# A change to a kernel

A Trainium2 kernel in raw Bass. Each change is traced through the code before it is run; then its result is given, and at the end why.

## The inputs

From the reference program:

~~~python
kernel_name = 'mk_prb_d1_jaxref_r8_a93fec'
_drawn_inputs = setup_inputs
def setup_inputs(seed: int=0):
    np.random.seed(seed)
    _w = jnp.asarray
    def _L0_attn_setup():
        import jax, jax.numpy as jnp
        import numpy as np
        import math
        FEATURE_DIM = 128
        NUM_HEADS = 16
        HEAD_SIZE = FEATURE_DIM // NUM_HEADS
        key = jax.random.key(seed)
        ks = jax.random.split(key, 5)
        B, T, C = (4, 256, FEATURE_DIM)
        scale = 1.0 / math.sqrt(C)
        x = jax.random.normal(ks[0], (B, T, C), dtype=jnp.float32)
        W_qkv = jax.random.uniform(ks[1], (3 * C, C), jnp.float32, -scale, scale)
        b_qkv = jax.random.uniform(ks[2], (3 * C,), jnp.float32, -scale, scale)
        W_out = jax.random.uniform(ks[3], (C, C), jnp.float32, -scale, scale)
        b_out = jax.random.uniform(ks[4], (C,), jnp.float32, -scale, scale)
        return {'x': x, 'W_qkv': W_qkv, 'b_qkv': b_qkv, 'W_out': W_out, 'b_out': b_out}
    _L0_attn_in = _L0_attn_setup()
    def _L0_ffn_setup():
        import jax, jax.numpy as jnp
        import numpy as np
        BLOCK = 16
        _GRID = jnp.array([0.0, 0.5, 1.0, 1.5, 2.0, 3.0, 4.0, 6.0], dtype=jnp.float32)
        _MID = jnp.array([0.25, 0.75, 1.25, 1.75, 2.5, 3.5, 5.0], dtype=jnp.float32)
        def fp4_quant_dequant(x):
            shape = x.shape
            xb = x.reshape(shape[:-1] + (shape[-1] // BLOCK, BLOCK))
            scale = jnp.max(jnp.abs(xb), axis=-1, keepdims=True) / 6.0
            scale = jnp.maximum(scale, jnp.float32(1e-12))
            xn = xb / scale
            idx = jnp.searchsorted(_MID, jnp.abs(xn))
            q = _GRID[idx] * jnp.sign(xn) * scale
            return q.reshape(shape)
        def fp4_linear(x, w):
            xq = fp4_quant_dequant(x)
            wq = fp4_quant_dequant(w)
            return jnp.einsum('bsk,nk->bsn', xq, wq)
        key = jax.random.key(seed)
        k1, k2, k3, k4 = jax.random.split(key, 4)
        H, I = (128, 352)
        x = jax.random.normal(k1, (4, 512, H), dtype=jnp.float32)
        w_gate = jax.random.normal(k2, (I, H), dtype=jnp.float32) * 0.02
        w_up = jax.random.normal(k3, (I, H), dtype=jnp.float32) * 0.02
        w_down = jax.random.normal(k4, (H, I), dtype=jnp.float32) * 0.02
        return {'x': x, 'w_gate': w_gate, 'w_up': w_up, 'w_down': w_down}
    _L0_ffn_in = _L0_ffn_setup()
    _d = {'L0_attn_x': _L0_attn_in['x'], 'L0_attn_W_qkv': _L0_attn_in['W_qkv'], 'L0_attn_b_qkv': _L0_attn_in['b_qkv'], 'L0_attn_W_out': _L0_attn_in['W_out'], 'L0_attn_b_out': _L0_attn_in['b_out'], 'L0_ffn_w_gate': _L0_ffn_in['w_gate'], 'L0_ffn_w_up': _L0_ffn_in['w_up'], 'L0_ffn_w_down': _L0_ffn_in['w_down']}
    _x0 = _d['L0_attn_x']
    _d['L0_attn_x'] = jax.random.normal(jax.random.fold_in(jax.random.key(seed), 1), (4, 1024, 128), dtype=_x0.dtype)
    del _x0
    return _d
def setup_inputs(seed=0):
    import zlib
    import numpy as np
    out = dict(_drawn_inputs(seed))
    spreads = {}
    factors = {'L0_attn_W_qkv': 3.095,
     'L0_ffn_w_gate': 5.652,
     'L0_ffn_w_up': 5.494,
     'L0_ffn_w_down': 5.517,
     'L0_attn_b_qkv': 3.08}
    for name, (base, spread) in spreads.items():
        noise = np.random.default_rng([zlib.crc32(name.encode()), seed]).standard_normal(out[name].shape)
        drawn = base * np.exp(spread * noise) if base else spread * noise
        out[name] = jnp.asarray(drawn.astype(out[name].dtype))
    for name, factor in factors.items():
        out[name] = (out[name] * factor).astype(out[name].dtype)
    return out
~~~

## The kernel

This version passes the check below. Parts that the changes do not touch are left out, as marked.

~~~python
from contextlib import ExitStack
import concourse.bass as bass
from concourse import mybir
F32 = mybir.dt.float32
BF16 = mybir.dt.bfloat16
I32 = mybir.dt.int32
ALU = mybir.AluOpType
ACT = mybir.ActivationFunctionType
AX_X = mybir.AxisListType.X
P = 128
B, T, C = 4, 1024, 128
H, HS = 16, 8
FF = 352
BLOCK = 16
TILES = B * T // P
BT = T // P
CT = 4
CW = CT * P
CHUNKS = TILES // CT
HG = 4
GB = H // HG
GROUPS = B * GB
FT = [(0, 128), (128, 128), (256, 96)]
EPS = 1e-5
SCALE = HS ** -0.5
QPART = [0, 0, 1, 1, 0, 2]
KPART = [0, 1, 0, 1, 2, 0]
NPAIR = len(QPART)
KROWS = NPAIR * HS
MROWS = 3
QROWS = KROWS + 2 * MROWS
HALF_Q = 16
STEPS = 2 * BT
LEAD = 12
PSLOTS = 4
STACK_DMAS = 4
QSTEPS = 9
HSTEPS = 6
def wait(eng, sem, value):
    if not (isinstance(value, int) and value <= 0):
        eng.wait_ge(sem, value)
def build(nc, x, wqkv, bqk_in, bv_in, wout, bout, wgate, wup, wdown, out):
    x_t = x.rearrange("b (n p) c -> p (b n) c", p=P)
    out_t = out.rearrange("b (n p) c -> p (b n) c", p=P)
    stacks_dram = nc.dram_tensor("stacks_dram", (2, 2, 2 * GROUPS, QROWS, 2 * CW), BF16).ap()
    o_dram = nc.dram_tensor("o_dram", (GROUPS, P, T), F32).ap()
    rden_dram = nc.dram_tensor("rden_dram", (GROUPS, HG, T), F32).ap()
    rowmax_dram = nc.dram_tensor("rowmax_dram", (2, MROWS, 32, P), BF16).ap()
    with ExitStack() as ctx:
        def sb(name, shape, dt):
            return ctx.enter_context(nc.sbuf_tensor(name, shape, dt))
        def sem(name):
            return ctx.enter_context(nc.semaphore(name))
        bank = [ctx.enter_context(nc.psum_tensor(f"bank{i}", [P, 512], F32)) for i in range(2)]
        mxbank = [ctx.enter_context(nc.psum_tensor(f"mxbank{i}", [P, 1024], F32)) for i in range(2)]
        obank = [ctx.enter_context(nc.psum_tensor(f"obank{i}", [P, 512], F32)) for i in range(2)]
        ident = sb("ident", [P, P], F32)
        probs = sb("probs", [P, PSLOTS, HG, 512], F32)
        late = sb("late", [P, 2, B, T], F32)
        oT, rdenT = late[:, 0, :, :], late[:, 1, :, :]
        rooms = {"probs": [probs[:, :, :, :].rearrange("p a b t -> p (a b t)"), 0],
                 "late": [late[:, :, :, :].rearrange("p a b t -> p (a b t)"), 0]}
        def carve(of, n, m):
            room = rooms[of]
            at = room[1]
            room[1] += n * m
            assert room[1] <= room[0].shape[1]
            return room[0][:, at:at + n * m].rearrange("p (n m) -> p n m", n=n)
# ... lines 69 to 75 left out
        wqkvT = sb("wqkvT", [P, 3, P], F32)
# ... lines 77 to 80 left out
        WN = 6 * P + FF
# ... lines 82 to 88 left out
        xnT = carve("late", 2, CW)
        xqT = carve("late", 2, CW)
        qk_f = carve("late", 2, CW)
        qk_r = carve("late", 2, CW)
        qk_p = sb("qk_p", [P, 2, 2, 3, CW], BF16)
        silu = carve("probs", CT, FF)
        up = carve("probs", CT, FF)
# ... lines 96 to 103 left out
        kst = sb("kst", [P, 2, 2, 2, 2, 512], BF16)
        minus_ones = sb("minus_ones", [MROWS, 2 * T], BF16)
        v_g = sb("v_g", [P, 2, BT, HG, 32], F32)
# ... lines 107 to 111 left out
        o_e = sb("o_e", [P, 2, 512], F32)
        den = sb("den", [P, 2, HG * T // P], F32)
        rden = sb("rden", [P, 2, HG * T // P], F32)
        res = sb("res", [P, 2, CT, P], F32)
# ... lines 116 to 125 left out
        part1, rem1, part2, part3 = sem("part1"), sem("rem1"), sem("part2"), sem("part3")
        parts_out = [sem(f"parts_out{half}") for half in range(2)]
        gate_up_psum, gate_up_evac, h_ready, hq_ready = sem("gate_up_psum"), sem("gate_up_evac"), sem("h_ready"), sem("hq_ready")
# ... lines 129 to 135 left out
        score_psum, probs_ready, pv_done, o_evac, vg_ready = sem("score_psum"), sem("probs_ready"), sem("pv_done"), sem("o_evac"), sem("vg_ready")
        o_out, den_in, rden_ready, rden_out = sem("o_out"), sem("den_in"), sem("rden_ready"), sem("rden_out")
        oT_in, att_ready, proj_psum = [sem(f"oT_in{b}") for b in range(B)], sem("att_ready"), sem("proj_psum")
        out_ready, out_done = sem("out_ready"), [sem(f"out_done{half}") for half in range(2)]
        def blocks(ap):
            return ap.rearrange("p (n k) -> p n k", k=BLOCK)
        class Steps:
            def __init__(self, dve, base):
                self.dve, self.count = dve, base
            def __call__(self, ins):
                ins.then_inc(quant_step, 1)
                self.count = self.count + 1
                self.dve.wait_ge(quant_step, self.count)
        def block_scales(step, src, n, scales, done):
            am, sc, r0, rs = (scales[:, i, 0:n] for i in range(4))
            step(nc.vector.tensor_reduce(am, blocks(src), AX_X, ALU.max, apply_absolute_value=True))
            step(nc.vector.tensor_scalar(sc, am, 1.0 / 6.0, 1e-12, ALU.mult, ALU.max))
            step(nc.vector.reciprocal(r0, sc))
            last = nc.vector.tensor_scalar(rs, r0, 1.0 - 2.0 ** -23, None, ALU.mult)
            if done is None:
                step(last)
            else:
                last.then_inc(done, 1)
        def times_scale(engine, dst, src, scale, n):
            return engine.tensor_tensor(blocks(dst), blocks(src), scale.unsqueeze(2).to_broadcast([P, n, BLOCK]), ALU.mult)
        def round_scaled(step, a, b, done):
            step(nc.vector.tensor_scalar(b.bitcast(I32), a.bitcast(I32), 0x7F800000, None, ALU.bitwise_and))
            step(nc.vector.tensor_scalar(b, b, 1.0, 1.5 * 2.0 ** 22, ALU.max, ALU.mult))
            step(nc.vector.tensor_tensor(a, a, b, ALU.add))
            last = nc.vector.tensor_tensor(a, a, b, ALU.subtract)
            if done is None:
                step(last)
            else:
                last.then_inc(done, 1)
        def quantise(step, src, dst, n, tmp, scales, done):
            a, b = tmp[:, 0, 0:n * BLOCK], tmp[:, 1, 0:n * BLOCK]
            block_scales(step, src, n, scales, None)
            step(times_scale(nc.vector, a, src, scales[:, 3, 0:n], n))
            round_scaled(step, a, b, None)
            times_scale(nc.vector, dst, a, scales[:, 1, 0:n], n).then_inc(done, 1)
        HB = CT * FF // BLOCK
        def flat_h(half):
            return h[:, half, :, :].rearrange("p n f -> p (n f)")
        block = ctx.enter_context(nc.Block())
        @block.sync
        def _(sp):
            for i in range(4):
                rows = slice(i * TILES // 4, (i + 1) * TILES // 4)
                sp.dma_start(x_all[:, rows, :], x_t[:, rows, :]).then_inc(x_in[i // 2], 16)
            sp.dma_start(wqkvT[:, :, :], wqkv).then_inc(b_in, 16)
            sp.dma_start(woutT[:, :], wout).then_inc(b_in, 16)
            sp.dma_start(bqk[:, :], bqk_in).then_inc(b_in, 16)
# ... lines 188 to 190 left out
            for i, w in enumerate((wgate, wup)):
                for j, (f0, rows) in enumerate(FT):
                    at = (3 * i + j) * P
                    sp.dma_start(w_nat[0:rows, at:at + P], w[f0:f0 + rows, :]).then_inc(w_in, 16)
            sp.dma_start(w_nat[:, 6 * P:WN], wdown).then_inc(w_in, 16)
            sp.wait_ge(init_ok, 1)
            for par in range(2):
                for p in range(2):
                    row = KROWS + MROWS * p
                    sp.dma_start(kst[row:row + MROWS, par, p, :, :, :], minus_ones[:, :]).then_inc(ones_in, 16)
            for half in range(2):
                sp.dma_start(stacks_dram[0, half, 0:2 * GROUPS:2, KROWS:QROWS, :],
                             kst[64:64 + GROUPS * 3, 0, :, half, :, :]).then_inc(zeros_out, 16)
            def store_parts(b, half):
                c = b * 2 + half
                for qk, order in enumerate((QPART, KPART)):
                    sp.wait_ge(part3, c * 2 + qk + 1)
                    for j, part in enumerate(order):
                        dst = stacks_dram[qk, half, bass.ds(b * (2 * GB), 2 * GB), HS * j:HS * (j + 1), :]
                        sp.dma_start(dst, qk_p[:, half, qk, part, :]).then_inc(parts_out[half], 16)
            with sp.Fori(0, B) as b:
                for half in range(2):
# ... lines 213 to 215 left out
            def load_stacks(G, par):
                for p in range(2):
                    sp.dma_start(kst[64 * p:64 * p + KROWS, par, p, :, :, :],
                                 stacks_dram[1, :, G * 2 + p, 0:KROWS, :].rearrange("h r t -> r h t")).then_inc(stacks_in, 16)
                for p, rows in ((0, QROWS), (1, KROWS)):
                    sp.dma_start(qst[64 * p:64 * p + rows, par, :, :, :],
                                 stacks_dram[0, :, G * 2 + p, 0:rows, :].rearrange("h r t -> r h t")).then_inc(stacks_in, 16)
            def max_rows(G, half, par):
                u = G * 2 + half
                sp.wait_ge(mrow_ready, u + 1)
                for j in range(MROWS):
                    dst = rowmax_dram[half, j, :, :].rearrange("n (a t) -> a n t", a=4)
                    sp.dma_start(dst, mrow[:, half, j, :]).then_inc(mrow_out, 16)
                sp.wait_ge(mrow_out, (u + 1) * (MROWS * 16))
                src = rowmax_dram[half, :, 0:HALF_Q, :].rearrange("j (p n) t -> p j (n t)", p=2)
                sp.dma_start(qst[KROWS:QROWS, par, half, :, :], src).then_inc(qrow_in, 16)
            def store_sums(G, half):
                sp.wait_ge(o_evac, G * 2 + half + 1)
                sp.dma_start(o_dram[G, :, half * 512:(half + 1) * 512], o_e[:, half, :]).then_inc(o_out, 16)
            def flat(dram, G):
                return dram[G, :, :].rearrange("h (a t) -> (h a) t", t=HG * T // P)
            def load_dens(G, par):
                wait(sp, o_out, (G + 1) * 32)
                src = o_dram[G, HS:P:32, :].rearrange("h (a t) -> h a t", t=HG * T // P)
                sp.dma_start(den[:, par, :], src).then_inc(den_in, 16)
            def store_rdens(G, par):
                sp.wait_ge(rden_ready, G + 1)
                sp.dma_start(flat(rden_dram, G), rden[:, par, :]).then_inc(rden_out, 16)
            def load_batch(b):
                src = o_dram[b * GB:(b + 1) * GB, :, :].rearrange("g (k r) t -> (g k) r t", r=32)[:, 0:HS, :]
                sp.dma_start(oT[:, b, :], src).then_inc(oT_in[b], 16)
                rd = rden_dram[b * GB:(b + 1) * GB, :, :].rearrange("g h t -> (g h) t")
                sp.dma_start(rdenT[:, b, :], rd.unsqueeze(1).to_broadcast([H, HS, T])).then_inc(oT_in[b], 16)
            def group(G, par, first, last):
                if not last:
                    wait(sp, score_psum, G * (STEPS * HG))
                    load_stacks(G + 1, 1 - par)
                if not first:
                    store_sums(G - 1, 1)
                max_rows(G, 1, par)
                if not first:
                    load_dens(G - 1, 1 - par)
                if last:
                    for b in range(B - 1):
                        load_batch(b)
                store_sums(G, 0)
                if not first:
                    store_rdens(G - 1, 1 - par)
                if not last:
                    max_rows(G + 1, 0, 1 - par)
# ... lines 266 to 275 left out
            store_rdens(GROUPS - 1, 1)
            sp.wait_ge(rden_out, 16 * GROUPS)
            load_batch(B - 1)
        @block.gpsimd
        def _(pool):
            nc.gpsimd.memset(w_nat[:, 0:6 * P], 1.0).then_inc(wpad_ok, 1)
            nc.gpsimd.memset(ident[:, :], 0.0).then_inc(ident_z, 1)
            pool.wait_ge(ident_z, 1)
            nc.gpsimd.affine_select(out=ident[:, :], in_=ident[:, :], compare_op=ALU.not_equal, fill=1.0,
                                    base=0, pattern=[[-1, P]], channel_multiplier=1).then_inc(ident_ok, 1)
# ... lines 286 to 290 left out
            nc.gpsimd.memset(v_all[:, :, :, :, HS:HS + 1], 1.0)
            nc.gpsimd.memset(v_g[:, :, :, :, :], 0.0).then_inc(init_ok, 1)
            def scale_h(c, half):
                pool.wait_ge(h_scales, c + 1)
                times_scale(nc.gpsimd, h_tmp[:, 0, :], flat_h(half), amax_h[:, 3, :], HB).then_inc(h_scaled, 1)
            def restore_h(c, half):
                pool.wait_ge(h_rounded, c + 1)
                times_scale(nc.gpsimd, hq[half][:, :, :].rearrange("p n f -> p (n f)"), h_tmp[:, 0, :],
                            amax_h[:, 1, :], HB).then_inc(hq_ready, 1)
            def add_ffn(c):
                pool.wait_ge(bias_added, c + 1)
                pool.wait_ge(ffn_ready, c + 1)
                xs = x_all[:, bass.ds(c * CT, CT), :]
                nc.gpsimd.tensor_tensor(xs, xs, ffn[:, :].rearrange("p (n c) -> p n c", n=CT),
                                        ALU.add).then_inc(res_ready, 1)
            def chunk(b, half, lag):
                c = b * 2 + half
                if lag == 2:
                    restore_h(c - 2, half)
                pool.wait_ge(xn_ready, c + 1)
                xs = x_all[:, bass.ds(c * CT, CT), :]
                nc.gpsimd.tensor_tensor(xs, xs, bout_b[:, :].unsqueeze(1).to_broadcast([P, CT, P]),
                                        ALU.add).then_inc(bias_added, 1)
                if lag:
                    scale_h(c - 1, 1 - half)
                for qk in range(2):
                    pool.wait_ge(part2, c * 2 + qk + 1)
                    nc.gpsimd.tensor_tensor(qk_p[:, half, qk, 2, :], qk_r[:, qk, :], qk_p[:, half, qk, 1, :],
                                            ALU.subtract).then_inc(part3, 1)
                if lag == 2:
                    add_ffn(c - 2)
                pool.wait_ge(gate_up_evac, (c + 1) * CT)
                nc.gpsimd.tensor_tensor(h[:, half, :, :], silu[:, :, :], up[:, :, :], ALU.mult).then_inc(h_ready, 1)
            pool.wait_ge(b_in, 80)
            chunk(0, 0, 0)
            chunk(0, 1, 1)
            with pool.Fori(1, B) as b:
                chunk(b, 0, 2)
                chunk(b, 1, 2)
            restore_h(CHUNKS - 2, 0)
            scale_h(CHUNKS - 1, 1)
            restore_h(CHUNKS - 1, 1)
            add_ffn(CHUNKS - 2)
            add_ffn(CHUNKS - 1)
            def group_values(G, par):
                wait(pool, pv_done, (G - 1) * STEPS)
                nc.gpsimd.tensor_copy(v_g[:, par, :, :, 0:HS + 1], v_all[:, G, :, :, :]).then_inc(vg_ready, 1)
            def max_parts(G, half):
                u = G * 2 + half
                steps = u * 3
                pool.wait_ge(mxT_ready, u + 1)
                wait(pool, qrow_in, (u - 1) * 16)
                nc.gpsimd.tensor_tensor(mrow[:, half, 0, :], mxT[:, half, :], zero32[:, :], ALU.add).then_inc(max_step, 1)
                pool.wait_ge(max_step, steps + 1)
                nc.gpsimd.tensor_tensor(mrem[:, half, :], mxT[:, half, :], mrow[:, half, 0, :],
                                        ALU.subtract).then_inc(max_step, 1)
                pool.wait_ge(max_step, steps + 2)
                nc.gpsimd.tensor_tensor(mrow[:, half, 1, :], mrem[:, half, :], zero32[:, :], ALU.add).then_inc(max_step, 1)
                pool.wait_ge(max_step, steps + 3)
                nc.gpsimd.tensor_tensor(mrow[:, half, 2, :], mrem[:, half, :], mrow[:, half, 1, :],
                                        ALU.subtract).then_inc(mrow_ready, 1)
            def group(G, par, last):
                if not last:
                    group_values(G + 1, 1 - par)
                max_parts(G, 1)
                if not last:
                    max_parts(G + 1, 0)
            pool.wait_ge(v_ready, CHUNKS * CT)
            group_values(0, 0)
            max_parts(0, 0)
# ... lines 361 to 366 left out
        def _(dve):
# ... lines 368 to 381 left out
            nc.vector.tensor_tensor(dsq, mdif, mdif, ALU.mult)
            nc.vector.tensor_scalar(sv, ssum, 1.0 / C, EPS, ALU.mult, ALU.add).then_inc(stat_step, 1)
            dve.wait_ge(stat_step, 6)
            nc.vector.scalar_tensor_tensor(out=varE[:, :], in0=dsq, scalar=0.25, in1=sv, op0=ALU.mult,
# ... lines 386 to 389 left out
            dve.wait_ge(rstd_step, 2)
            nc.vector.tensor_tensor(r1, r0, r0, ALU.mult).then_inc(rstd_step, 1)
            dve.wait_ge(rstd_step, 3)
            nc.vector.scalar_tensor_tensor(out=r2, in0=r1, scalar=-0.5, in1=varE[:, :], op0=ALU.mult,
                                           op1=ALU.mult).then_inc(rstd_step, 1)
            dve.wait_ge(rstd_step, 4)
            nc.vector.scalar_tensor_tensor(out=r3, in0=r2, scalar=1.5, in1=r0, op0=ALU.add,
                                           op1=ALU.mult).then_inc(rstd_step, 1)
            dve.wait_ge(rstd_step, 5)
            dve.wait_ge(b_in, 80)
            dve.wait_ge(init_ok, 1)
            def steps_before(c):
                return 2 * QSTEPS + (c - 1) * (QSTEPS + HSTEPS)
            def scales_h(c, half, step):
                dve.wait_ge(h_ready, c + 1)
                wait(dve, hq_ready, c)
                block_scales(step, flat_h(half), HB, amax_h, h_scales)
            def round_h(c, step):
                dve.wait_ge(h_scaled, c + 1)
                round_scaled(step, h_tmp[:, 0, :], h_tmp[:, 1, :], h_rounded)
            def chunk(b, half, first=False):
                c = b * 2 + half
                wait(dve, xnT_psum, c - 1)
                for k in range(CT):
                    t = c * CT + k
                    s = nc.vector.tensor_scalar(xn[:, half, k * P:(k + 1) * P], x_all[:, t, :],
                                                mean[:, bass.ds(t, 1)], rstd[:, 3, bass.ds(t, 1)], ALU.subtract, ALU.mult)
                s.then_inc(xn_ready, 1)
                dve.wait_ge(xn_ready, c + 1)
                wait(dve, xqT_psum, c - 1)
                step = Steps(dve, 0 if first else steps_before(c))
                quantise(step, xn[:, half, :], xq[:, half, :], CW // BLOCK, q_tmp, amax, xq_ready)
                if first:
                    dve.wait_ge(w_in, 16 * 7)
                    dve.wait_ge(wpad_ok, 1)
                    quantise(step, w_nat[:, :], w_nat[:, :], WN // BLOCK, h_tmp, amax_h, wq_ready)
                else:
                    scales_h(c - 1, 1 - half, step)
                for qk in range(2):
                    dve.wait_ge(part1, c * 2 + qk + 1)
                    wait(dve, part3, c * 2)
                    nc.vector.tensor_tensor(qk_r[:, qk, :], qk_f[:, qk, :], qk_p[:, half, qk, 0, :],
                                            ALU.subtract).then_inc(rem1, 1)
                dve.wait_ge(v_psum, (c + 1) * CT)
                for k in range(CT):
                    dst = v_all[:, bass.ds(b * GB, GB), half * CT + k, :, 0:HS]
                    src = obank[1][:, k * P:(k + 1) * P]
                    nc.vector.tensor_tensor(dst, src.rearrange("p (g h d) -> p g h d", g=GB, d=HS),
                                            bv_b[:, :].rearrange("p (g h d) -> p g h d", g=GB, d=HS),
                                            ALU.add).then_inc(v_ready, 1)
                if not first:
                    round_h(c - 1, step)
            chunk(0, 0, True)
# ... lines 443 to 449 left out
            def maxima(G, half, lo, hi):
                for n in range(lo, hi):
                    col = (n % 2) * 8 + (n // 2 % 2) * 4 + n // 4
                    dve.wait_ge(max_psum, G * 32 + half * 16 + n + 1)
                    nc.vector.tensor_reduce(mx[:, half, col:col + 1], mxbank[n % 2][:, :], AX_X,
                                            ALU.max).then_inc(max_read, 1)
            def turn_maxima(G, half):
                u = G * 2 + half
                dve.wait_ge(max_read, u * 16 + 16)
                wait(dve, mrow_ready, u - 1)
                nc.vector.transpose(mxT[:, half, :], mx[:, half, :]).then_inc(mxT_ready, 1)
            def reciprocals(G, par):
                dve.wait_ge(den_in, (G + 1) * 16)
                nc.vector.reciprocal(rden[:, par, :], den[:, par, :]).then_inc(rden_ready, 1)
            def group(G, par, first, last):
                maxima(G, 1, 8, 16)
                turn_maxima(G, 1)
                if last:
                    reciprocals(G - 1, 1 - par)
                if not last:
                    maxima(G + 1, 0, 0, 16)
                    if not first:
                        reciprocals(G - 1, 1 - par)
                    turn_maxima(G + 1, 0)
                    maxima(G + 1, 1, 0, 8)
# ... lines 475 to 482 left out
            def batch(b):
                dve.wait_ge(oT_in[b], 32)
                for half in range(2):
                    tok = slice(half * 512, (half + 1) * 512)
                    nc.vector.tensor_tensor(oT[:, b, tok], oT[:, b, tok], rdenT[:, b, tok], ALU.mult).then_inc(att_ready, 1)
                for half in range(2):
                    c = b * 2 + half
                    dve.wait_ge(proj_psum, (c + 1) * CT)
                    wait(dve, out_done[half], b * 16)
                    nc.vector.tensor_tensor(res[:, half, :, :], obank[half][:, :].rearrange("p (n c) -> p n c", n=CT),
                                            x_all[:, c * CT:(c + 1) * CT, :], ALU.add).then_inc(out_ready, 1)
            dve.wait_ge(res_ready, CHUNKS)
            for b in range(B):
                if b == B - 1:
                    reciprocals(GROUPS - 1, 1)
                batch(b)
        @block.scalar
        def _(act):
            act.wait_ge(rstd_step, 1)
            nc.scalar.activation(std[:, :], varE[:, :], ACT.Sqrt).then_inc(std_ready, 1)
            def weights_turned():
                for i in range(9):
                    act.wait_ge(wt_ready, i + 1)
                    rows = P
                    if i < 6:
                        rows = FT[i % 3][1]
                        dst, kp = wguT[:, i // 3, FT[i % 3][0]:FT[i % 3][0] + rows], P
                    else:
                        kp = FT[i - 6][1]
                        dst = wdT[0:kp, i - 6, :]
                    nc.scalar.activation(dst, mxbank[i % 2][0:kp, 0:rows], ACT.Copy).then_inc(wt_copied, 1)
            act.wait_ge(b_in, 80)
            def ffn_out(c):
                for k in range(CT):
                    n = c * CT + k
                    act.wait_ge(hqT_psum, n + 1)
                    if k >= 2:
                        act.wait_ge(down_done, n - 1)
                    src = (bank[1], obank[0])[k % 2]
                    nc.scalar.activation(hqT[:, k % 2, 0:2 * P], src[:, 0:2 * P], ACT.Copy)
                    nc.scalar.activation(hqT[0:96, k % 2, 2 * P:3 * P], src[0:96, 2 * P:3 * P],
                                         ACT.Copy).then_inc(hqT_ready, 1)
                act.wait_ge(down_done, (c + 1) * CT)
                if isinstance(c, int) and c == CHUNKS - 1:
                    act.wait_ge(res_ready, CHUNKS - 1)
                    out_bank = obank[1][:, :]
                else:
                    act.wait_ge(h_ready, c + 2)
                    out_bank = mxbank[0][:, 512:1024]
                nc.scalar.activation(ffn[:, :], out_bank, ACT.Copy).then_inc(ffn_ready, 1)
            def chunk(b, half, first=False, lag=True):
                c = b * 2 + half
                act.wait_ge(xnT_psum, c + 1)
                wait(act, v_psum, (c - 1) * CT)
                nc.scalar.activation(xnT[:, half, :], bank[0][:, :], ACT.Copy).then_inc(xnT_ready, 1)
                for qk in range(2):
                    act.wait_ge(qk_psum, c * 2 + qk + 1)
                    wait(act, rem1, c * 2)
                    nc.scalar.activation(qk_f[:, qk, :], (bank[1], obank[0])[qk][:, :], ACT.Identity,
                                         bias=bqk[:, qk:qk + 1]).then_inc(qk_evac, 1)
                for qk in range(2):
                    act.wait_ge(qk_evac, c * 2 + qk + 1)
                    wait(act, parts_out[half], b * (2 * NPAIR * 16))
                    nc.scalar.activation(qk_p[:, half, qk, 0, :], qk_f[:, qk, :], ACT.Copy).then_inc(part1, 1)
                if first:
                    weights_turned()
                if lag:
                    ffn_out(c - 2)
                act.wait_ge(xqT_psum, c + 1)
                wait(act, gate_up_psum, (c - 1) * CT)
                nc.scalar.activation(xqT[:, half, :], bank[0][:, :], ACT.Copy).then_inc(xqT_ready, 1)
                for k in range(CT):
                    act.wait_ge(gate_up_psum, c * CT + k + 1)
                    wait(act, h_ready, c)
                    nc.scalar.activation(silu[:, k, :], mxbank[k % 2][:, 0:FF], ACT.Silu)
                    nc.scalar.activation(up[:, k, :], mxbank[k % 2][:, 512:512 + FF], ACT.Copy).then_inc(gate_up_evac, 1)
                for qk in range(2):
                    act.wait_ge(rem1, c * 2 + qk + 1)
                    nc.scalar.activation(qk_p[:, half, qk, 1, :], qk_r[:, qk, :], ACT.Copy).then_inc(part2, 1)
            chunk(0, 0, True, False)
            chunk(0, 1, False, False)
            with act.Fori(1, B) as b:
                chunk(b, 0)
                chunk(b, 1)
            ffn_out(CHUNKS - 2)
            ffn_out(CHUNKS - 1)
            def exps(G, s):
                for k in range(HG):
                    n = G * (STEPS * HG) + s * HG + k
                    act.wait_ge(score_psum, n + 1)
                    if k == 0:
                        wait(act, pv_done, G * STEPS + s - PSLOTS + 1)
                    nc.scalar.activation(probs[:, slot(G, s), k, :], bank[k % 2][:, :], ACT.Exp,
                                         scale=SCALE).then_inc(probs_ready, 1)
            def evacuate(G, half):
                act.wait_ge(pv_done, G * STEPS + (half + 1) * BT)
                wait(act, o_out, (G * 2 + half) * 16)
                nc.scalar.activation(o_e[:, half, :], obank[half][:, :], ACT.Copy).then_inc(o_evac, 1)
            def group(G, first, last):
                for s in range(STEPS):
                    exps(G, s)
                    if s == 1 and not first:
                        evacuate(G - 1, 1)
                    if s == BT + 1:
                        evacuate(G, 0)
                if last:
                    evacuate(G, 1)
            group(0, True, False)
            with act.Fori(0, (GROUPS - 2) // 2) as j:
                group(j * 2 + 1, False, False)
                group(j * 2 + 2, False, False)
            group(GROUPS - 1, False, True)
            with act.Fori(0, B) as b:
                for half in range(2):
                    c = b * 2 + half
                    act.wait_ge(out_ready, c + 1)
                    act.dma_start(out_t[:, bass.ds(c * CT, CT), :], res[:, half, :, :]).then_inc(out_done[half], 16)
            for half in range(2):
                act.wait_ge(out_done[half], 16 * B)
        @block.tensor
        def _(pe):
            pe.wait_ge(ident_ok, 1)
            pe.wait_ge(b_in, 80)
            def turn_weights():
                pe.wait_ge(wq_ready, 1)
                for i in range(9):
                    wait(pe, wt_copied, i - 1)
                    if i < 6:
                        rows = FT[i % 3][1]
                        nc.tensor.transpose(mxbank[i % 2][:, 0:rows], w_nat[0:rows, i * P:(i + 1) * P],
                                            ident[0:rows, 0:rows]).then_inc(wt_ready, 1)
                    else:
                        f0, kp = FT[i - 6]
                        nc.tensor.transpose(mxbank[i % 2][0:kp, 0:P], w_nat[:, 6 * P + f0:6 * P + f0 + kp],
                                            ident[:, :]).then_inc(wt_ready, 1)
                pe.wait_ge(wt_copied, 9)
            def ffn_down(c, half):
                def turn(k):
                    if k >= 2:
                        pe.wait_ge(hqT_ready, c * CT + k - 1)
                    for j, (f0, rows) in enumerate(FT):
                        m = nc.tensor.transpose((bank[1], obank[0])[k % 2][0:rows, j * P:(j + 1) * P],
                                                hq[half][:, k, f0:f0 + rows], ident[:, :])
                    m.then_inc(hqT_psum, 1)
                out_bank = mxbank[0][:, 512:1024]
                if isinstance(c, int) and c == CHUNKS - 1:
                    out_bank = obank[1][:, :]
                    pe.wait_ge(v_ready, CHUNKS * CT)
                pe.wait_ge(hq_ready, c + 1)
                turn(0)
                for k in range(CT):
                    if k + 1 < CT:
                        turn(k + 1)
# ... lines 636 to 640 left out
            def chunk(b, half, first=False, lag=True):
                c = b * 2 + half
                pe.wait_ge(xn_ready, c + 1)
                wait(pe, xqT_ready, c)
                for k in range(CT):
                    m = nc.tensor.transpose(bank[0][:, k * P:(k + 1) * P], xn[:, half, k * P:(k + 1) * P], ident[:, :])
                m.then_inc(xnT_psum, 1)
                pe.wait_ge(xnT_ready, c + 1)
                wait(pe, qk_evac, c * 2)
                for qk in range(2):
                    nc.tensor.matmul((bank[1], obank[0])[qk][:, :], wqkvT[:, qk, :], xnT[:, half, :],
                                     start=True, stop=True).then_inc(qk_psum, 1)
                wait(pe, v_ready, c * CT)
                for k in range(CT):
                    nc.tensor.matmul(obank[1][:, k * P:(k + 1) * P], xnT[:, half, k * P:(k + 1) * P],
                                     wqkvT[:, 2, :], start=True, stop=True).then_inc(v_psum, 1)
                if first:
                    turn_weights()
                if lag:
                    pe.wait_ge(qk_evac, c * 2 + 2)
                    ffn_down(c - 2, half)
                pe.wait_ge(xq_ready, c + 1)
                for k in range(CT):
                    m = nc.tensor.transpose(bank[0][:, k * P:(k + 1) * P], xq[:, half, k * P:(k + 1) * P], ident[:, :])
                m.then_inc(xqT_psum, 1)
                pe.wait_ge(xqT_ready, c + 1)
                if lag:
                    pe.wait_ge(ffn_ready, c - 1)
                for k in range(CT):
                    wait(pe, gate_up_evac, c * CT + k - 1)
                    nc.tensor.matmul(mxbank[k % 2][:, 0:FF], xqT[:, half, k * P:(k + 1) * P], wguT[:, 0, 0:FF],
                                     start=True, stop=True)
                    nc.tensor.matmul(mxbank[k % 2][:, 512:512 + FF], xqT[:, half, k * P:(k + 1) * P],
                                     wguT[:, 1, 0:FF], start=True, stop=True).then_inc(gate_up_psum, 1)
            chunk(0, 0, True, False)
            chunk(0, 1, False, False)
            with pe.Fori(1, B) as b:
                chunk(b, 0)
                chunk(b, 1)
            pe.wait_ge(gate_up_evac, CHUNKS * CT)
            ffn_down(CHUNKS - 2, 0)
            pe.wait_ge(ffn_ready, CHUNKS - 1)
            def row_scores(G, par, half, step, parts=range(4)):
                for part in parts:
                    n, s = 2 * step + part // 2, part % 2
                    p, i, t = n % 2, n // 2 % 2, n // 4
                    if s == 0:
                        wait(pe, max_read, G * 32 + half * 16 + n - 1)
                    m = nc.tensor.matmul(mxbank[n % 2][:, s * 512:(s + 1) * 512],
                                         qst[:, par, half, i, t * P:(t + 1) * P],
                                         kst[:, par, p, s, i, :], start=True, stop=True)
                    if s == 1:
                        m.then_inc(max_psum, 1)
            def maxima_step(G, par, s, last, parts):
                if s < STEPS - LEAD:
                    row_scores(G, par, 1, s + LEAD - BT, parts)
                elif not last:
                    if s == STEPS - LEAD and parts[0] == 0:
                        pe.wait_ge(stacks_in, (G + 2) * (16 * STACK_DMAS))
                    k = s - (STEPS - LEAD)
                    row_scores(G + 1, 1 - par, k // BT, k % BT, parts)
            def scores(G, par, s, ks):
                half, st = s // BT, s % BT
                for k in ks:
                    n = G * (STEPS * HG) + s * HG + k
                    wait(pe, probs_ready, n - 1)
                    p, i = k % 2, k // 2
                    nc.tensor.matmul(bank[k % 2][:, :], kst[:, par, p, st // CT, i, st % CT * P:(st % CT + 1) * P],
                                     qst[:, par, half, i, :],
                                     start=True, stop=True).then_inc(score_psum, 1)
            def weigh(G, par, s):
                half, st = s // BT, s % BT
                if s == 0:
                    pe.wait_ge(vg_ready, G + 1)
                if st == 0:
                    wait(pe, o_evac, G * 2 + half - 1)
                pe.wait_ge(probs_ready, G * (STEPS * HG) + (s + 1) * HG)
                for k in range(HG):
                    m = nc.tensor.matmul(obank[half][32 * k:32 * k + 32, :], v_g[:, par, st, k, :],
                                         probs[:, slot(G, s), k, :], start=(st == 0), stop=(st == BT - 1))
                m.then_inc(pv_done, 1)
            def group(G, par, first, last):
                for s in range(STEPS):
                    if s % BT == 0:
                        pe.wait_ge(qrow_in, (G * 2 + s // BT + 1) * 16)
                    for k, parts in enumerate(((0,), (1, 2), (3,), ())):
                        scores(G, par, s, (k,))
                        if parts:
                            maxima_step(G, par, s, last, parts)
                    if s > 0:
                        weigh(G, par, s - 1)
                    elif not first:
                        weigh(G - 1, 1 - par, STEPS - 1)
                if last:
                    weigh(G, par, STEPS - 1)
# ... lines 736 to 738 left out
            for k in range(LEAD):
                if k == LEAD // 2:
                    ffn_down(CHUNKS - 1, 1)
                row_scores(0, 0, k // BT, k % BT)
            pe.wait_ge(ffn_ready, CHUNKS)
            group(0, 0, True, False)
            with pe.Fori(0, (GROUPS - 2) // 2) as j:
                group(j * 2 + 1, 1, False, False)
                group(j * 2 + 2, 0, False, False)
            group(GROUPS - 1, 1, False, True)
            for b in range(B):
                for half in range(2):
                    c = b * 2 + half
                    pe.wait_ge(att_ready, c + 1)
                    if c < 2:
                        pe.wait_ge(o_evac, 2 * GROUPS - 1 + half)
                    else:
                        pe.wait_ge(out_ready, c - 1)
                    for k in range(CT):
                        nc.tensor.matmul(obank[half][:, k * P:(k + 1) * P], oT[:, b, half * 512 + k * P:half * 512 + (k + 1) * P],
                                         woutT[:, :], start=True, stop=True).then_inc(proj_psum, 1)
def slot(G, s):
    return s % 4
def kernel(**inputs):
    import numpy as np
    import concourse.bacc as bacc
# ... lines 765 to 768 left out
    def by_parity(v):
        return v.reshape(GB, 2, 2, HS, -1).transpose(0, 2, 3, 1, 4).reshape(P, -1)
# ... lines 771 to 782 left out
    aps = [nc.dram_tensor(f"in_{n}", v.shape, mybir.dt.from_np(v.dtype), kind="ExternalInput").ap() for n, v in arrays.items()]
    aps.append(nc.dram_tensor("out_y", (B, T, C), F32, kind="ExternalOutput").ap())
# ... lines 785 to 788 left out
~~~

## The check

Each version is built for the chip and then run in the instruction-level simulator with its race detector on. The run must end, and the outputs must be finite and agree with the reference within bounds. A version can fail by a data race, a semaphore race, a deadlock, NaN or inf, wrong values, a read of memory that it has not written, or a refusal by the build. The simulator fills memory that was never written with NaN and refuses most reads of bytes that still belong to an earlier tile. The race detector takes semaphore waits and drains, with what follows from them, as order. Queue order serves between TensorE's matmuls and transposes, except in the row-tile case below; on another engine it does not order a compute instruction's write after an earlier compute instruction's read, whatever the distance. It also counts as data races, when nothing orders them, two engines on one PSUM bank and 32-partition quadrant, reads included; two matmuls from different row tiles of one tiling mode into one bank and quadrant; and two Pool instructions in which different Q7 cores both read or both write the same 16 partitions, the cores being counted from each operand's start partition. A wait on an engine's compute instruction covers its earlier compute instructions. Most reads of SBUF or PSUM bytes last written under another tensor's name are refused, padding included.

## Change 1, to the kernel above

~~~diff
--- before.py
+++ after.py
@@ -51,9 +51,9 @@
             return ctx.enter_context(nc.sbuf_tensor(name, shape, dt))
         def sem(name):
             return ctx.enter_context(nc.semaphore(name))
-        bank = [ctx.enter_context(nc.psum_tensor(f"bank{i}", [P, 512], F32)) for i in range(2)]
+        bank = [ctx.enter_context(nc.psum_tensor(f"bank{i}", [P, 512], F32)) for i in range(3)]
         mxbank = [ctx.enter_context(nc.psum_tensor(f"mxbank{i}", [P, 1024], F32)) for i in range(2)]
-        obank = [ctx.enter_context(nc.psum_tensor(f"obank{i}", [P, 512], F32)) for i in range(2)]
+        obank = ctx.enter_context(nc.psum_tensor("obank", [P, 512], F32))
         ident = sb("ident", [P, P], F32)
         probs = sb("probs", [P, PSLOTS, HG, 512], F32)
         late = sb("late", [P, 2, B, T], F32)
@@ -297,6 +297,9 @@
                 pool.wait_ge(h_rounded, c + 1)
                 times_scale(nc.gpsimd, hq[half][:, :, :].rearrange("p n f -> p (n f)"), h_tmp[:, 0, :],
                             amax_h[:, 1, :], HB).then_inc(hq_ready, 1)
+            def gated(c, half):
+                pool.wait_ge(gate_up_evac, (c + 1) * CT)
+                nc.gpsimd.tensor_tensor(h[:, half, :, :], silu[:, :, :], up[:, :, :], ALU.mult).then_inc(h_ready, 1)
             def add_ffn(c):
                 pool.wait_ge(bias_added, c + 1)
                 pool.wait_ge(ffn_ready, c + 1)
@@ -307,6 +310,8 @@
                 c = b * 2 + half
                 if lag == 2:
                     restore_h(c - 2, half)
+                if lag:
+                    gated(c - 1, 1 - half)
                 pool.wait_ge(xn_ready, c + 1)
                 xs = x_all[:, bass.ds(c * CT, CT), :]
                 nc.gpsimd.tensor_tensor(xs, xs, bout_b[:, :].unsqueeze(1).to_broadcast([P, CT, P]),
@@ -319,8 +324,6 @@
                                             ALU.subtract).then_inc(part3, 1)
                 if lag == 2:
                     add_ffn(c - 2)
-                pool.wait_ge(gate_up_evac, (c + 1) * CT)
-                nc.gpsimd.tensor_tensor(h[:, half, :, :], silu[:, :, :], up[:, :, :], ALU.mult).then_inc(h_ready, 1)
             pool.wait_ge(b_in, 80)
             chunk(0, 0, 0)
             chunk(0, 1, 1)
@@ -328,9 +331,10 @@
                 chunk(b, 0, 2)
                 chunk(b, 1, 2)
             restore_h(CHUNKS - 2, 0)
+            gated(CHUNKS - 1, 1)
             scale_h(CHUNKS - 1, 1)
+            add_ffn(CHUNKS - 2)
             restore_h(CHUNKS - 1, 1)
-            add_ffn(CHUNKS - 2)
             add_ffn(CHUNKS - 1)
             def group_values(G, par):
                 wait(pool, pv_done, (G - 1) * STEPS)
@@ -433,7 +437,7 @@
                 dve.wait_ge(v_psum, (c + 1) * CT)
                 for k in range(CT):
                     dst = v_all[:, bass.ds(b * GB, GB), half * CT + k, :, 0:HS]
-                    src = obank[1][:, k * P:(k + 1) * P]
+                    src = bank[2][:, k * P:(k + 1) * P]
                     nc.vector.tensor_tensor(dst, src.rearrange("p (g h d) -> p g h d", g=GB, d=HS),
                                             bv_b[:, :].rearrange("p (g h d) -> p g h d", g=GB, d=HS),
                                             ALU.add).then_inc(v_ready, 1)
@@ -489,7 +493,7 @@
                     c = b * 2 + half
                     dve.wait_ge(proj_psum, (c + 1) * CT)
                     wait(dve, out_done[half], b * 16)
-                    nc.vector.tensor_tensor(res[:, half, :, :], obank[half][:, :].rearrange("p (n c) -> p n c", n=CT),
+                    nc.vector.tensor_tensor(res[:, half, :, :], (obank, bank[2])[half][:, :].rearrange("p (n c) -> p n c", n=CT),
                                             x_all[:, c * CT:(c + 1) * CT, :], ALU.add).then_inc(out_ready, 1)
             dve.wait_ge(res_ready, CHUNKS)
             for b in range(B):
@@ -518,14 +522,14 @@
                     act.wait_ge(hqT_psum, n + 1)
                     if k >= 2:
                         act.wait_ge(down_done, n - 1)
-                    src = (bank[1], obank[0])[k % 2]
+                    src = (bank[1], obank)[k % 2]
                     nc.scalar.activation(hqT[:, k % 2, 0:2 * P], src[:, 0:2 * P], ACT.Copy)
                     nc.scalar.activation(hqT[0:96, k % 2, 2 * P:3 * P], src[0:96, 2 * P:3 * P],
                                          ACT.Copy).then_inc(hqT_ready, 1)
                 act.wait_ge(down_done, (c + 1) * CT)
                 if isinstance(c, int) and c == CHUNKS - 1:
                     act.wait_ge(res_ready, CHUNKS - 1)
-                    out_bank = obank[1][:, :]
+                    out_bank = bank[2][:, :]
                 else:
                     act.wait_ge(h_ready, c + 2)
                     out_bank = mxbank[0][:, 512:1024]
@@ -538,7 +542,7 @@
                 for qk in range(2):
                     act.wait_ge(qk_psum, c * 2 + qk + 1)
                     wait(act, rem1, c * 2)
-                    nc.scalar.activation(qk_f[:, qk, :], (bank[1], obank[0])[qk][:, :], ACT.Identity,
+                    nc.scalar.activation(qk_f[:, qk, :], (bank[1], obank)[qk][:, :], ACT.Identity,
                                          bias=bqk[:, qk:qk + 1]).then_inc(qk_evac, 1)
                 for qk in range(2):
                     act.wait_ge(qk_evac, c * 2 + qk + 1)
@@ -556,9 +560,9 @@
                     wait(act, h_ready, c)
                     nc.scalar.activation(silu[:, k, :], mxbank[k % 2][:, 0:FF], ACT.Silu)
                     nc.scalar.activation(up[:, k, :], mxbank[k % 2][:, 512:512 + FF], ACT.Copy).then_inc(gate_up_evac, 1)
-                for qk in range(2):
-                    act.wait_ge(rem1, c * 2 + qk + 1)
-                    nc.scalar.activation(qk_p[:, half, qk, 1, :], qk_r[:, qk, :], ACT.Copy).then_inc(part2, 1)
+                    if k < 2:
+                        act.wait_ge(rem1, c * 2 + k + 1)
+                        nc.scalar.activation(qk_p[:, half, k, 1, :], qk_r[:, k, :], ACT.Copy).then_inc(part2, 1)
             chunk(0, 0, True, False)
             chunk(0, 1, False, False)
             with act.Fori(1, B) as b:
@@ -572,18 +576,18 @@
                     act.wait_ge(score_psum, n + 1)
                     if k == 0:
                         wait(act, pv_done, G * STEPS + s - PSLOTS + 1)
-                    nc.scalar.activation(probs[:, slot(G, s), k, :], bank[k % 2][:, :], ACT.Exp,
+                    nc.scalar.activation(probs[:, slot(G, s), k, :], bank[k % 3][:, :], ACT.Exp,
                                          scale=SCALE).then_inc(probs_ready, 1)
             def evacuate(G, half):
                 act.wait_ge(pv_done, G * STEPS + (half + 1) * BT)
                 wait(act, o_out, (G * 2 + half) * 16)
-                nc.scalar.activation(o_e[:, half, :], obank[half][:, :], ACT.Copy).then_inc(o_evac, 1)
+                nc.scalar.activation(o_e[:, half, :], obank[:, :], ACT.Copy).then_inc(o_evac, 1)
             def group(G, first, last):
                 for s in range(STEPS):
                     exps(G, s)
-                    if s == 1 and not first:
+                    if s == 0 and not first:
                         evacuate(G - 1, 1)
-                    if s == BT + 1:
+                    if s == BT:
                         evacuate(G, 0)
                 if last:
                     evacuate(G, 1)
@@ -621,12 +625,12 @@
                     if k >= 2:
                         pe.wait_ge(hqT_ready, c * CT + k - 1)
                     for j, (f0, rows) in enumerate(FT):
-                        m = nc.tensor.transpose((bank[1], obank[0])[k % 2][0:rows, j * P:(j + 1) * P],
+                        m = nc.tensor.transpose((bank[1], obank)[k % 2][0:rows, j * P:(j + 1) * P],
                                                 hq[half][:, k, f0:f0 + rows], ident[:, :])
                     m.then_inc(hqT_psum, 1)
                 out_bank = mxbank[0][:, 512:1024]
                 if isinstance(c, int) and c == CHUNKS - 1:
-                    out_bank = obank[1][:, :]
+                    out_bank = bank[2][:, :]
                     pe.wait_ge(v_ready, CHUNKS * CT)
                 pe.wait_ge(hq_ready, c + 1)
                 turn(0)
@@ -648,11 +652,11 @@
                 pe.wait_ge(xnT_ready, c + 1)
                 wait(pe, qk_evac, c * 2)
                 for qk in range(2):
-                    nc.tensor.matmul((bank[1], obank[0])[qk][:, :], wqkvT[:, qk, :], xnT[:, half, :],
+                    nc.tensor.matmul((bank[1], obank)[qk][:, :], wqkvT[:, qk, :], xnT[:, half, :],
                                      start=True, stop=True).then_inc(qk_psum, 1)
                 wait(pe, v_ready, c * CT)
                 for k in range(CT):
-                    nc.tensor.matmul(obank[1][:, k * P:(k + 1) * P], xnT[:, half, k * P:(k + 1) * P],
+                    nc.tensor.matmul(bank[2][:, k * P:(k + 1) * P], xnT[:, half, k * P:(k + 1) * P],
                                      wqkvT[:, 2, :], start=True, stop=True).then_inc(v_psum, 1)
                 if first:
                     turn_weights()
@@ -703,9 +707,9 @@
                 half, st = s // BT, s % BT
                 for k in ks:
                     n = G * (STEPS * HG) + s * HG + k
-                    wait(pe, probs_ready, n - 1)
+                    wait(pe, probs_ready, (n, n - 3, n - 3, n - 2)[k])
                     p, i = k % 2, k // 2
-                    nc.tensor.matmul(bank[k % 2][:, :], kst[:, par, p, st // CT, i, st % CT * P:(st % CT + 1) * P],
+                    nc.tensor.matmul(bank[k % 3][:, :], kst[:, par, p, st // CT, i, st % CT * P:(st % CT + 1) * P],
                                      qst[:, par, half, i, :],
                                      start=True, stop=True).then_inc(score_psum, 1)
             def weigh(G, par, s):
@@ -713,20 +717,19 @@
                 if s == 0:
                     pe.wait_ge(vg_ready, G + 1)
                 if st == 0:
-                    wait(pe, o_evac, G * 2 + half - 1)
+                    wait(pe, o_evac, G * 2 + half)
                 pe.wait_ge(probs_ready, G * (STEPS * HG) + (s + 1) * HG)
                 for k in range(HG):
-                    m = nc.tensor.matmul(obank[half][32 * k:32 * k + 32, :], v_g[:, par, st, k, :],
+                    m = nc.tensor.matmul(obank[32 * k:32 * k + 32, :], v_g[:, par, st, k, :],
                                          probs[:, slot(G, s), k, :], start=(st == 0), stop=(st == BT - 1))
                 m.then_inc(pv_done, 1)
             def group(G, par, first, last):
                 for s in range(STEPS):
                     if s % BT == 0:
                         pe.wait_ge(qrow_in, (G * 2 + s // BT + 1) * 16)
-                    for k, parts in enumerate(((0,), (1, 2), (3,), ())):
+                    for k in range(HG):
+                        maxima_step(G, par, s, last, (k,))
                         scores(G, par, s, (k,))
-                        if parts:
-                            maxima_step(G, par, s, last, parts)
                     if s > 0:
                         weigh(G, par, s - 1)
                     elif not first:
@@ -755,7 +758,7 @@
                     else:
                         pe.wait_ge(out_ready, c - 1)
                     for k in range(CT):
-                        nc.tensor.matmul(obank[half][:, k * P:(k + 1) * P], oT[:, b, half * 512 + k * P:half * 512 + (k + 1) * P],
+                        nc.tensor.matmul((obank, bank[2])[half][:, k * P:(k + 1) * P], oT[:, b, half * 512 + k * P:half * 512 + (k + 1) * P],
                                          woutT[:, :], start=True, stop=True).then_inc(proj_psum, 1)
 def slot(G, s):
     return s % 4
~~~

### Trace

1. The hunks, in order.
   - PSUM: `bank` grows from two to three tensors; `obank` becomes one tensor.
   - Pool: `gated(c, half)` takes the silu*up product out of the end of `chunk`. It runs for c-1 after `restore_h(c-2)`, and once in the tail. `add_ffn(CHUNKS - 2)` moves before the last `restore_h`.
   - DVE: v source `bank[2]`; projection source `(obank, bank[2])[half]`.
   - ACT: `obank[1]` becomes `bank[2]`, `obank[0]` becomes `obank`; part2 copies move into the gate/up loop at k<2; exps read `bank[k % 3]`; both halves evacuate `obank`, one step earlier.
   - PE: the same renames; score waits become `(n, n - 3, n - 3, n - 2)[k]`; `weigh` waits `o_evac` for `G * 2 + half`; each maxima part goes before its score; projection writes `(obank, bank[2])[half]`.

2. PSUM space. bank takes 3 x 2 KiB, mxbank 2 x 4 KiB, obank 2 KiB: 16 KiB per partition, eight banks. It was 4 + 8 + 4 = 16 KiB before. It fits, and every matmul still stays in one bank.

3. Pool move: does `h` get overwritten too early? `gated(2)` writes h[0] in chunk 3. Its last readers are DVE `scales_h(0)` and Pool `scale_h(0)` in chunk 1. In chunk 2 `restore_h(0)` waits `h_rounded` 1, which follows `h_scaled` 1, the completion of that `scale_h`. The order holds through semaphores.

4. Is `hq[half]` free when `restore_h(c-2)` runs, now without the product wait in front of it? At c=4, hq[0] was read by `ffn_down(0)`. Pool's chunk 3 ended with `add_ffn(1)`, waiting `ffn_ready` 2, and ACT raises that only after `down_done` of chunk 1. That lies after `ffn_down(0)` on PE. At the end, `restore_h(7)` follows `add_ffn(6)`, which lies beyond `ffn_down(5)`.

5. `ffn` has one buffer. `ffn_out(c)` waits `act.wait_ge(h_ready, c + 2)`, which stands in for `add_ffn(c-1)` being done. The increment for c+1 now sits in Pool chunk c+2, and `add_ffn(c-1)` is in Pool chunk c+1, still earlier. For c=6, `h_ready` 8 comes from the tail `gated(7)`, after `add_ffn(5)` in chunk 7. For c=7, `res_ready` 7 comes from the moved `add_ffn(6)`.

6. Could the prep phase deadlock? Trip c=2: `restore_h(0)` needs `h_rounded` 1, from the end of DVE chunk 1, which needs `h_scaled` 1 from Pool chunk 1. Pool chunk 1 starts with `gated(0)`, needing only `gate_up_evac` 4. ACT chunk 1 needs `h_ready` 1, which that supplies. ACT's new `rem1` waits inside the loop need DVE chunk c past `scales_h(c-1)`, so `h_ready` c, from `gated(c-1)` on `gate_up_evac` c*4 of the previous ACT chunk. In the tail, `add_ffn(6)` needs `ffn_ready` 7, fed by `restore_h(6)` and `gated(7)`, both earlier on Pool. No cycle appears. The DVE tail (lines 443 to 449) is left out; its printed helpers need `h_ready` 8, which is supplied.

7. `qk_p` part 1 written earlier: `parts_out[half]` is already awaited before part 0 in the same ACT chunk. `qk_r` is guarded by DVE's `wait(dve, part3, c * 2)`. Both stay guarded.

8. Score banks. k=0 and k=3 share bank 0; k=1 is bank 1, k=2 is bank 2. With base 4: k=0, n=4, follows score 3, wait 4. k=1, n=5, follows score 1, wait 2. k=2, n=6, follows score 2, wait 3. k=3, n=7, follows score 4, wait 5. Each wait counts exactly the exp that last read the bank. For G=0 the first uses follow `pe.wait_ge(ffn_ready, CHUNKS)`, which covers bank 1, `bank[2]` and `obank`; bank 0 was released by `xqT_ready`.

9. One accumulator for both halves. Evacuation u=2G+half reads `obank`, and `weigh` at st=0 needs u earlier evacuations: `wait(pe, o_evac, G * 2 + half)`. Trip G=1: scores(1,0), then weigh(0,15), raising `pv_done` to 16. ACT does exps(1,0), then `evacuate(0, 1)` on `pv_done` 16, so `o_evac` is 2. PE at s=1 does scores(1,1), whose k=3 score needs exp k=0 of that step, which ACT runs after the evacuation. Then weigh(1,0) waits for 2. At s=8, weigh(1,7) gives `pv_done` 24, `evacuate(1, 0)` gives 3, and weigh(1,8) waits for 3. The `o_out` waits ask for stores that SP issues earlier. This works.

10. Maxima before scores: at s=4 PE waits `stacks_in` for G+1, which SP issues once `score_psum` reaches G*64, before group G's own scores are needed. `max_read` depends only on DVE. No new cycle.

11. The handover to the projection. PE code, with the condition unchanged: `if c < 2: pe.wait_ge(o_evac, 2 * GROUPS - 1 + half)`. GROUPS is 16. For c=0 it waits for 31; for c=1, 32. Evacuation 31 is `evacuate(15, 0)`; evacuation 32 is `evacuate(15, 1)`. Under the old code obank[0] was finished at 31. Now c=0 writes `obank`, which also holds the sums of (15, half 1), read by evacuation 32. Does anything else order the c=0 matmuls after that read?

12. The other wait is `pe.wait_ge(att_ready, 1)`. DVE raises it in `batch(0)`, after `oT_in[0]` 32 and `res_ready`. SP issues `load_batch(0)` in the last group, after `load_dens(14)` (`o_out` 480, group 14's stores) and before `store_sums(15, 0)`. DVE calls `reciprocals(GROUPS - 1, 1)` only at b=3. None of these depends on `o_evac` 32. PE's own `probs_ready` wait in weigh(15,15) covers ACT's exps, which precede the evacuation in ACT's queue, and so does not cover it. `o_evac` 31 was met already at weigh(15,8).

13. So after weigh(15,15) PE may issue the c=0 matmul into `obank[:, 0:128]` as soon as `att_ready` is 1, while ACT copies `obank[:, :]` after `pv_done` 256. Those are unordered accesses to the same bytes by two engines. The Trainium skill's PSUM page also says TensorE writing and ScalarE reading one bank and quadrant at once is a collision that the hardware neither arbitrates nor stalls.

14. The c=1 case: `bank[2]` waits for 32, which covers the last exps. For c>=2, `out_ready` c-1 covers DVE's read of the same bank.

15. Weighing. The Pool reordering, the score rotation and the shared accumulator inside the groups hold. The handover wait for c=0 is one evacuation short, on every schedule as far as declared order goes. Overwritten sums of group 15 would follow as wrong values, but the unordered access is met first. Forecast: a data race between PE's first projection matmuls and ACT's `evacuate(15, 1)` on `obank`.

Verdict before the run: it fails with a data race (chance of passing: 4 in 100).

### Result

The version failed with a data race.

~~~text
PsumBankConflict: PSUM bank conflict (core 0): Activation READ(obank) and the earlier PE WRITE(obank) both use PSUM bank 7, partitions 0-31, and nothing orders them: the earlier instruction is PE instruction #3453 and engine Activation is only synchronized with PE instructions through #3449.
Prior Instruction I-5360 :  PE Matmult out=[dt.float32@obank_set+384:[[512, 128], [1, 128]]] in=[dt.float32@woutT_set:[[128, 128], [1, 128]], dt.float32@late_set+384:[[8192, 128], [1, 128]]] start_tensor_calc=True stop_tensor_calc=True tile_size=(128, 128) tile_position=(0, 0)  update:S[proj_psum]++1
Current Instruction I-3312 : ACT Activation wait:S[o_out]>=496 out=[dt.float32@o_e_set+512:[[1024, 128], [1, 512]]] in=[dt.float32@obank_set:[[512, 128], [1, 512]], 0, 1, 0] func=ActivationFunctionType.Copy  update:S[o_evac]++1
~~~

## Trying a fix

Steps 11 to 13 found this fault. PE #3453, at `obank_set+384` with `late_set+384`, is the k=3 projection matmul of c=0; the ACT Copy waiting `o_out` 496 is `evacuate(15, 1)`. The c=0 wait must count evacuation 32, as the c=1 wait already does.

~~~diff
--- before.py
+++ after.py
@@ -755,5 +755,5 @@
                     pe.wait_ge(att_ready, c + 1)
                     if c < 2:
-                        pe.wait_ge(o_evac, 2 * GROUPS - 1 + half)
+                        pe.wait_ge(o_evac, 2 * GROUPS)
                     else:
                         pe.wait_ge(out_ready, c - 1)
~~~

Waiting for `o_evac` 32 puts every projection write after ACT's last read of `obank`, and after all exps on `bank[2]`. Evacuation 32 needs only `pv_done` 256 and `o_out` 496, both supplied without the projection, so no deadlock should arise. Later writes follow `out_ready`. The run had already reached the first projection matmuls, so only that last phase could hide a second fault; wrong values from earlier phases remain a small risk. Chance of passing: 94 in 100.

The patched version passed the check.

The run confirms that waiting for all 32 evacuations closes the race and that no later fault or deadlock shows in the check; the patched version was not run on a chip. It cures the fault and gives up no part of the change. Giving half 0 `bank[2]` and half 1 `obank`, on PE and DVE alike, with the old wait kept, looks open too, but was not tried. The forecast's "only that last phase could hide a second fault" is too narrow: the message also stops ACT at a copy of group 15's sums, with their store and the last reciprocals still to come.

## Why change 1 failed

The deciding rule is the checker's: accesses of two engines to one PSUM bank and 32-partition quadrant need an order made by semaphores. Before the change the same wait was exact: c=0 wrote `obank[0]`, emptied at evacuation 31, and c=1 wrote `obank[1]`, emptied at 32.

A chip is exposed too. The collision that step 13 cites can return wrong data to the copy, and a projection write that lands before the copy loses the sums.

The trace in hindsight. Steps 11 to 13 decided it and hold. Step 13 named the k=0 columns, while the message catches the k=3 matmul of the same loop.

Step 10 is false in "`max_read` depends only on DVE". DVE's queue also waits for `mrow_ready` from Pool in `turn_maxima`, and for `den_in` in `reciprocals`, which leads through SP's `o_out` wait to ACT's `o_evac` and PE's `pv_done`. No cycle came of it in the run.

The patched version differs only in this wait and passes, so the check bears out the conclusions of steps 3 to 10 that no race or deadlock lies there. Step 6 noted the DVE tail as left out; the finding does not rest on it.

To carry over. When two PSUM accumulators are merged into one, recompute every wait that releases either of them, including those in a later phase that reuses the bank: a count that freed the first half's bank is one evacuation short for a shared one.
